# A change to a kernel

A Trainium2 kernel in Tile for eight cores. Each change is traced through the code before it is run; then its result is given, and at the end why.

## The inputs

From the reference program:

~~~python
kernel_name = 'mk_hybrid_d1_jaxref_r8_85cd35'
~~~

The reference program's inputs, by name, type and shape, before any split over the cores:

~~~text
L0_attn_a_x: bfloat16 [2, 2048, 128]
L0_attn_a_Wqkv: bfloat16 [384, 128]
L0_attn_a_Wproj: bfloat16 [128, 128]
L0_attn_a_bproj: bfloat16 [128]
L0_attn_b_W_pe: bfloat16 [8, 62]
L0_attn_b_b_pe: bfloat16 [62]
L0_attn_b_stt_energy: bfloat16 [1, 16, 1, 31]
L0_attn_b_W_fc: bfloat16 [128, 128]
L0_attn_b_gamma: bfloat16 [128]
L0_attn_b_beta: bfloat16 [128]
L0_ffn_ln_gamma: bfloat16 [128]
L0_ffn_ln_beta: bfloat16 [128]
L0_ffn_router_w: bfloat16 [8, 128]
L0_ffn_w12: bfloat16 [8, 1024, 128]
L0_ffn_w3: bfloat16 [8, 128, 512]
~~~

## The kernel

This version passes the check below. Parts that the changes do not touch are left out, as marked.

~~~python
from contextlib import ExitStack, contextmanager
import concourse.bass as bass
from concourse import mybir
from concourse.libnrt import PhysicalAddress, get_dma_mask_from_physical
from concourse.masks import make_identity
from concourse.replica_groups import logical_to_physical_core_id
BF = mybir.dt.bfloat16
F32 = mybir.dt.float32
I32 = mybir.dt.int32
U32 = mybir.dt.uint32
AF = mybir.ActivationFunctionType
ALU = mybir.AluOpType
AX = mybir.AxisListType
ET = mybir.EngineType
ALL = [list(range(8))]
NT = 4
# ... lines 17 to 23 left out
def kernel(tc, ins, outs):
    nc = tc.nc
    ins = {k: v[:] for k, v in ins.items()}
    V, S, G, T = nc.vector, nc.scalar, nc.gpsimd, nc.tensor
    def flat(ap):
        return ap.rearrange("p a b -> p (a b)")
    @contextmanager
    def after(*engines):
        with ExitStack() as st:
            for e in engines:
                prev = next((i for i in reversed(nc.cur_bb.bb.instructions) if i.engine == e), None)
                if prev is not None:
# ... lines 36 to 38 left out
    def ordered(*engines):
# ... lines 40 to 42 left out
        assert nc.cur_bb is bb
        traced = bb.bb.instructions
        start = next(k for k in reversed(range(len(traced))) if traced[k] is last) + 1
# ... lines 46 to 52 left out
    with (
        tc.sbuf_pool(name="const", bufs=1) as cp,
        tc.sbuf_pool(name="work", bufs=2) as wp,
        tc.sbuf_pool(name="one", bufs=1) as op,
        tc.tile_pool(name="dram", bufs=1, space=bass.MemoryType.DRAM) as dp,
        ExitStack() as psum,
    ):
        banks = [psum.enter_context(tc.psum_pool(name=f"bank{i}", bufs=1, reuse_waits="tile")) for i in range(8)]
        class Rot:
            def __init__(self, *idx):
                self.idx, self.k = idx, 0
            def tile(self, shape, dtype, name, tag=None):
                p = banks[self.idx[self.k % len(self.idx)]]
                self.k += 1
                return p.tile(shape, dtype, name=name, tag="bank")
# ... lines 68 to 81 left out
        eps = cp.tile([128, 3], F32, name="eps")
        for i, v in enumerate((1e-5, 1e-10, 1e-6)):
            V.memset(eps[:, i : i + 1], v)
# ... lines 85 to 88 left out
        G.affine_select(out=maskh[:], in_=maskh[:], pattern=[[-8, 16]], compare_op=ALU.is_ge, fill=0.0, base=0, channel_multiplier=1)
        G.affine_select(out=maskh[:], in_=maskh[:], pattern=[[8, 16]], compare_op=ALU.is_ge, fill=0.0, base=7, channel_multiplier=-1)
        mask8 = cp.tile([128, 16, 8], BF, name="mask8")
        G.tensor_copy(mask8[:], maskh[:].unsqueeze(2).broadcast_to([128, 16, 8]))
        pid = G.partition_id()
# ... lines 94 to 100 left out
        G.tensor_copy(q8[:], flat(i84[:]))
        pidf = cp.tile([128, 1], F32, name="pidf")
        G.tensor_copy(pidf[:], r8[:, bass.ds(pid, 1)])
        qf = cp.tile([128, 1], F32, name="qf")
        G.tensor_copy(qf[:], q8[:, bass.ds(pid, 1)])
        b4f = cp.tile([128, 1], F32, name="b4f")
        G.tensor_tensor(b4f[:], pidf[:], qf[:], ALU.subtract)
        b4e = cp.tile([128, 1], F32, name="b4e")
        G.tensor_scalar(b4e[:], b4f[:], 4.0, None, ALU.add)
# ... lines 110 to 113 left out
        G.tensor_tensor(sel_bt[:], sel_bt[:], ge4[:], ALU.mult)
        def stat_tiles(nm):
            return (
                op.tile([128, NT, 6], F32, name=nm + "st"),
                op.tile([128, NT, 2], F32, name=nm + "mv"),
                op.tile([128, NT], F32, name=nm + "rs"),
# ... lines 120 to 123 left out
        def rstd(s, mul, which, a=0, b=NT):
            S.activation(s[2][:, a:b], s[1][:, a:b, 1], AF.Abs_reciprocal_sqrt, bias=eps[:, which : which + 1], scale=mul)
        def preload(func, after):
            d = wp.tile([128, 1], F32, name="dummy")
            S.activation(d[:], after, func)
        def norm(out, xt, s, n, eng=None):
            (eng or V).tensor_scalar(out, xt, s[1][:, n, 0:1], s[2][:, n : n + 1], ALU.subtract, ALU.mult)
        def late_consts(c):
# ... lines 132 to 135 left out
            G.tensor_scalar(pm1f[:], pidf[:], -1.0, None, ALU.add)
            selp = c["selp"] = cp.tile([128, 2, 8], F32, name="selp")
            G.tensor_tensor(selp[:, 0], sel_lt[:], ge4[:], ALU.mult)
            G.tensor_scalar(selp[:, 1], r8[:], pm1f[:], None, ALU.is_lt)
            G.tensor_tensor(selp[:, 1], selp[:, 1], ge4[:], ALU.mult)
            c["par"] = par
            base_s = cp.tile([128, 1], F32, name="base_s")
            G.tensor_scalar(base_s[:], qf[:], 512.0, None, ALU.mult)
# ... lines 144 to 146 left out
            G.tensor_scalar(cntf[:], iu[:], base_s[:], None, ALU.add)
# ... lines 148 to 153 left out
            G.tensor_tensor(wblk[:], wpe_rep[:].unsqueeze(2).broadcast_to([128, 62, 16]), maskh[:].unsqueeze(1).broadcast_to([128, 62, 16]), ALU.mult)
            bpeh = cp.tile([1, 62], BF, name="bpeh")
            G.tensor_copy(bpeh[:, 31:62], bpe_row[:, 31:62])
            G.tensor_scalar(bpeh[:, 0:31], bpe_row[:, 0:31], 0.5, None, ALU.mult)
# ... lines 158 to 165 left out
            c["oall"] = op.tile([128, 8, 2, 256], BF, name="oall")
            c["cid"] = cp.tile([128, 544, 2], BF, name="cid")
            G.memset(c["cid"][:, 542:544, :], 0.0)
        def late_pieces(c):
            rcn = cp.tile([128, 5], F32, name="rcn")
            dg = c["dg"] = cp.tile([128, 5, 128], F32, name="dg")
            zer = cp.tile([128, 1024], BF, name="zer")
            def counts():
                V.reciprocal(rcn[:], c["cntf"][:])
                V.tensor_tensor(rcn[:, 0:1], rcn[:, 0:1], c["posm"][:], ALU.mult)
            def diag(*js):
                def f():
                    for j in js:
                        G.tensor_scalar(dg[:, j, :], identf[:], rcn[:, j : j + 1], None, ALU.mult)
                return f
            def zero():
                G.memset(zer[:], 0.0)
                nc.sync.dma_start(out=c["skew"][:].rearrange("n p c -> p n c"), in_=zer[:].unsqueeze(1).broadcast_to([128, NT, 1024]))
                nc.sync.dma_start(out=c["oall"][:].rearrange("p r a c -> p (r a c)").rearrange("p (u v) -> p u v", u=4), in_=zer[:].unsqueeze(1).broadcast_to([128, 4, 1024]))
            def one(i):
                return lambda: G.tensor_scalar(c["CW"][:, :, :, i, 8:9].rearrange("p a b c -> p (a b) c"), c["cwo"][:].unsqueeze(2), par[:, i : i + 1], None, ALU.mult)
            return {13: counts, 15: diag(0), 17: diag(1), 18: diag(2), 20: diag(3), 22: diag(4), 24: zero, 26: one(0), 28: one(1)}
# ... lines 188 to 196 left out
        with after(ET.SP):
# ... lines 198 to 203 left out
            nc.sync.dma_start(out=flat(stt_hk[:]), in_=ins["L0_attn_b_stt_energy"].rearrange("a h b k -> (a b) (h k)").broadcast_to([128, 496]))
            nc.sync.dma_start(out=gb_bc[:, 0, :], in_=ins["L0_attn_b_gamma"].unsqueeze(0).broadcast_to([128, 128]))
            nc.sync.dma_start(out=gb_bc[:, 1, :], in_=ins["L0_attn_b_beta"].unsqueeze(0).broadcast_to([128, 128]))
        W12 = cp.tile([128, 8, 8, 128], BF, name="W12")
        W3 = cp.tile([128, 8, 4, 128], BF, name="W3")
        kve = op.tile([128, 8, 9], F32, name="kve")
        x1 = op.tile([128, NT, 128], F32, name="x1")
        s1 = stat_tiles("m1")
        C = {}
        identf = cp.tile([128, 128], F32, name="identf")
        lngb = cp.tile([128, 2], F32, name="lngb")
        ebase = cp.tile([128, 4], F32, name="ebase")
        onesf = cp.tile([128, 128], F32, name="onesf")
        tri_s = cp.tile([128, 128], BF, name="tri_s")
        tri = cp.tile([128, 128], BF, name="tri")
        sel_lt = cp.tile([128, 8], F32, name="sel_lt")
        wpe_rep = cp.tile([128, 62], BF, name="wpe_rep")
        wfcT = cp.tile([128, 128], BF, name="wfcT")
        rtT = cp.tile([128, 8], BF, name="rtT")
        par = cp.tile([128, 2], F32, name="par")
        alt = cp.tile([1, 2, 128], BF, name="alt")
        def pool_consts():
            make_identity(nc, identf[:])
            G.tensor_copy(lngb[:], lngb_b[:])
            G.memset(onesf[:], 1.0)
            G.memset(ebase[:], 2.718281828459045)
            G.affine_select(out=tri[:], in_=ones[:], pattern=[[1, 128]], compare_op=ALU.is_ge, fill=0.0, base=0, channel_multiplier=-1)
            G.affine_select(out=tri_s[:], in_=ones[:], pattern=[[1, 128]], compare_op=ALU.is_ge, fill=0.0, base=-1, channel_multiplier=-1)
            G.tensor_scalar(sel_lt[:], r8[:], pidf[:], None, ALU.is_lt)
        pp0, pp1, pj0, pj1, pt_ = Rot(0, 1), Rot(3, 4), Rot(2), Rot(5), Rot(6, 7)
        if True:
            wqT = cp.tile([128, 3, 128], BF, name="wqT")
            xn = op.tile([128, NT, 128], BF, name="xn")
            xnT = op.tile([128, 512], BF, name="xnT")
            phik = op.tile([128, NT, 128], BF, name="phik")
            vx = op.tile([128, NT, 129], BF, name="vx")
            phiq = op.tile([128, 512], BF, name="phiq")
            w12m = cp.tile([128, 8, 128], BF, name="w12m")
            w3m = cp.tile([128, 4, 128], BF, name="w3m")
            wprojT = cp.tile([128, 128], BF, name="wprojT")
            kvm = op.tile([128, 16, 8], F32, name="kvm")
            kvs = op.tile([128, 9], F32, name="kvs")
            sa = stat_tiles("a")
            def phi_act(ps):
                e = wp.tile([128, 512], BF, name="phie", bufs=3)[:, 0 : ps.shape[1]]
                S.activation(e, ps, AF.Exp)
                return e
            def phi_dve(out, ps, e):
                V.tensor_scalar(e, e, 1.0, None, ALU.min)
                V.scalar_tensor_tensor(out, ps, 0.0, e, ALU.max, ALU.add)
            with ordered(*STRICT):
                preload(AF.Abs_reciprocal_sqrt, eps[:, 0:1])
                pt = pt_.tile([128, 1024], BF, name="pt", tag="t")
                for j in range(3):
                    T.transpose(pt[:, 128 * j : 128 * j + 128], wq_raw[:, j, :], ident[:])
                S.copy(flat(wqT[:]), pt[:, 0:384])
# ... lines 260 to 264 left out
                rstd(sa, 1.0, 0)
                preload(AF.Exp, sa[2][:, 0:1])
                ptx = [pt_.tile([128, 1024], BF, name=f"ptx{i}", tag="t") for i in range(2)]
# ... lines 268 to 271 left out
                S.copy(xnT[:, 256:512], ptx[1][:, 0:256])
                kps = [p_.tile([128, 2, 128], F32, name=f"kps{i}", tag="p") for i, p_ in enumerate((pp0, pp1))]
                for n in range(NT):
                    T.matmul(kps[n // 2][:, n % 2, :], xnT[:, 128 * n : 128 * n + 128], wqT[:, 1, :], start=True, stop=True)
                vps = pp0.tile([128, 512], F32, name="vps", tag="p")
                for n in range(NT):
                    T.matmul(vps[:, 128 * n : 128 * n + 128], xnT[:, 128 * n : 128 * n + 128], wqT[:, 2, :], start=True, stop=True)
                ek = [phi_act(flat(kps[i][:])) for i in range(2)]
                S.copy(vx[:, :, 0:128], vps[:].rearrange("p (n c) -> p n c", n=NT))
                for i in range(2):
                    phi_dve(phik[:, 2 * i : 2 * i + 2, :].rearrange("p n c -> p (n c)"), flat(kps[i][:]), ek[i])
                pt12 = pt_.tile([128, 1024], BF, name="pt12", tag="t")
                for e in range(8):
                    T.transpose(pt12[:, 128 * e : 128 * e + 128], w12_raw[:, e, :], ident[:])
                S.copy(flat(w12m[:]), pt12[:])
                qps = pp1.tile([128, 512], F32, name="qps", tag="p")
                T.matmul(qps[:], wqT[:, 0, :], xnT[:], start=True, stop=True)
                kvps = pp0.tile([128, 129], F32, name="kvps", tag="p")
                for n in range(NT):
                    T.matmul(kvps[:], phik[:, n, :], vx[:, n, :], start=(n == 0), stop=(n == NT - 1))
                V.tensor_tensor(kvm[:], kvps[:, 0:128].rearrange("p (h m) -> p h m", m=8), mask8[:], ALU.mult)
                V.tensor_copy(kvs[:, 8:9], kvps[:, 128:129])
                V.tensor_reduce(kvs[:, 0:8], kvm[:].rearrange("p h m -> p m h"), AX.X, ALU.add)
                eq = phi_act(qps[:])
                phi_dve(phiq[:], qps[:], eq)
                pt3 = pt_.tile([128, 1024], BF, name="pt3", tag="t")
# ... lines 298 to 300 left out
                S.copy(flat(w3m[:]), pt3[:, 0:512])
                S.copy(wprojT[:], pt3[:, 512:640])
                preload(AF.Abs_reciprocal_sqrt, eps[:, 0:1])
                prj = [p_.tile([128, 2, 128], F32, name=f"prj{i}", tag="prj") for i, p_ in enumerate((pj0, pj1))]
                for n in range(NT):
                    T.matmul(prj[n // 2][:, n % 2, :], ident[:], xb[:, n, :], start=(n % 2 == 0), stop=False, skip_group_check=True)
                for n in range(NT):
                    T.matmul(prj[n // 2][:, n % 2, :], ones[0:1, :], bproj_row[:], start=False, stop=False, skip_group_check=True)
                ptw = pt_.tile([128, 1024], BF, name="ptw", tag="t")
# ... lines 310 to 314 left out
                wrp = pp1.tile([128, 64], F32, name="wrp", tag="p")
                T.matmul(wrp[:, 0:62], flat(rep8[:]), wpe8[:], start=True, stop=True)
                for i in range(2):
                    T.matmul(wrp[:, 62 + i : 63 + i], alt[:, i, :], ones[0:1, 0:1], start=True, stop=True)
                S.copy(wfcT[:], ptw[:, 0:128])
                S.copy(rtT[:], ptw[:, 128:136])
                S.activation(wpe_rep[:, 0:31], wrp[:, 0:31], AF.Copy, scale=0.5)
                S.copy(wpe_rep[:, 31:62], wrp[:, 31:62])
                S.copy(par[:], wrp[:, 62:64])
            with tc.collective(replica_groups=ALL, shared_outs=[W12[:], W3[:], kve[:]], sems=6) as cc:
                s = cc.sems
                def send12(i):
                    cc.remote_dma_broadcast_einops(W12[:, :, 2 * i : 2 * i + 2, :], w12m[:, 2 * i : 2 * i + 2, :], remote_sem=s[i], repeat="R p e f -> S p R e f")
                send12(0)
                cc.remote_dma_broadcast_einops(kve[:], kvs[:], remote_sem=s[5], repeat="R p f -> S p R f")
                cc.remote_dma_broadcast_einops(W3[:], w3m[:], remote_sem=s[4], repeat="R p e f -> S p R e f")
                for i in range(1, 4):
                    send12(i)
                cc.wait_inc(s[5], 16, acquire=[kve[:]])
                with after(ET.Pool):
                    pool_consts()
                    late_consts(C)
                for i in range(4):
                    cc.wait_inc(s[i], 16, acquire=[W12[:, :, 2 * i : 2 * i + 2, :]])
                cc.wait_inc(s[4], 16, acquire=[W3[:]])
            def warm(n):
                jk = pt_.tile([128, 1024], BF, name="jk", tag="t")
                for _ in range(n):
                    T.transpose(jk[:, 0:128], ident[:], ident[:])
            with ordered(*STRICT):
                kvt = op.tile([128, 8, 9], F32, name="kvt")
                V.tensor_tensor(kvt[:], kve[:], sel_bt[:].unsqueeze(2).broadcast_to([128, 8, 9]), ALU.mult)
                kvsum = op.tile([128, 9], F32, name="kvsum")
                V.tensor_reduce(kvsum[:], kvt[:].rearrange("p r f -> p f r"), AX.X, ALU.add)
                KS = op.tile([128, 128], BF, name="KS")
                V.tensor_scalar(KS[:], flat(mask8[:]), kvsum[:, 8:9], None, ALU.mult)
                warm(14)
                KV = op.tile([128, 16, 8], BF, name="KV")
                V.tensor_tensor(KV[:], kvsum[:, 0:8].unsqueeze(1).broadcast_to([128, 16, 8]), mask8[:], ALU.mult)
                attT = op.tile([128, 512], BF, name="attT")
                dn, oo = [], []
                for i in range(2):
                    d_ = (pp0, pp1)[i].tile([128, 256], F32, name=f"dn{i}", tag="p")
                    T.matmul(d_[:], KS[:], phiq[:, 256 * i : 256 * i + 256], start=True, stop=True)
                    dn.append(d_)
                for i in range(2):
                    o_ = (pp0, pp1)[i].tile([128, 256], F32, name=f"oo{i}", tag="p")
                    T.matmul(o_[:], flat(KV[:]), phiq[:, 256 * i : 256 * i + 256], start=True, stop=True)
                    oo.append(o_)
                warm(6)
                for i in range(2):
                    cs_ = slice(256 * i, 256 * i + 256)
                    dq = wp.tile([128, 256], F32, name="dq")
                    S.activation(dq[:], dn[i][:], AF.Square, bias=eps[:, 2:3])
                    S.activation(dq[:], dq[:], AF.Abs_reciprocal_sqrt)
                    V.tensor_tensor(attT[:, cs_], oo[i][:], dq[:], ALU.mult)
                    for n in (2 * i, 2 * i + 1):
                        T.matmul(prj[i][:, n % 2, :], attT[:, 128 * n : 128 * n + 128], wprojT[:], start=False, stop=True, skip_group_check=True)
                warm(14)
                for n in range(NT):
                    V.bn_stats(s1[0][:, n, :], prj[n // 2][:, n % 2, :])
                for n in range(NT):
                    V.bn_aggr(s1[1][:, n, :], s1[0][:, n, :])
                rstd(s1, 1.0 + 1e-5, 1)
                preload(AF.Silu, s1[2][:, 0:1])
                xh1 = op.tile([128, NT, 128], F32, name="xh")
                def x1_copy(i):
# ... lines 382 to 449 stand in the diff
                srt = op.tile([128, NT, 8], F32, name="srt")
                sri = op.tile([128, NT, 8], U32, name="sri")
                idx = op.tile([128, NT, 2], F32, name="idx")
                oh = op.tile([128, 2, NT, 8], F32, name="oh")
                mask = op.tile([128, NT, 8], BF, name="mask")
                posl = op.tile([128, NT + 1, 8], F32, name="posl")
                cev = op.tile([128, 8, 8], F32, name=nm + "cev")
                d2 = op.tile([128, NT], F32, name="d2")
                sm = op.tile([128, NT], F32, name="sm")
                p12 = op.tile([128, 2, NT], F32, name="p12")
                gw = op.tile([128, 2, NT, 8], F32, name="gw")
                cm = op.tile([128, 8, 8], F32, name="cm")
                pre = op.tile([128, 8], F32, name="pre")
                kept = op.tile([128, NT, 8], F32, name="kept")
                def r_low():
                    for i in range(2):
                        V.scalar_tensor_tensor(xlo[:, 256 * i : 256 * i + 256], ptf[i][:], lngb[:, 0:1], xTb[:, 256 * i : 256 * i + 256], ALU.mult, ALU.subtract)
                def r_logits():
                    for n in range(NT):
                        T.matmul(lg[:, n, :], xT[:, 128 * n : 128 * n + 128], rtT[:], start=True, stop=False)
                        T.matmul(lg[:, n, :], xlo[:, 128 * n : 128 * n + 128], rtT[:], start=False, stop=True)
                def r_max():
                    V.tensor_scalar(lgs[:], lg[:], -1e4, 1e4, ALU.max, ALU.min)
                    for n in range(NT):
                        V.max(srt[:, n, :], lgs[:, n, :])
                def r_index():
                    for n in range(NT):
                        V.max_index(sri[:, n, :], srt[:, n, :], lgs[:, n, :])
                    G.tensor_copy(idx[:], sri[:, :, 0:2])
                def r_onehot():
                    V.tensor_tensor(
                        oh[:].rearrange("p k n e -> p n k e"),
                        r8[:].unsqueeze(1).unsqueeze(1).broadcast_to([128, NT, 2, 8]),
                        idx[:].unsqueeze(3).broadcast_to([128, NT, 2, 8]),
                        ALU.is_equal,
                    )
                    G.tensor_tensor(mask[:], oh[:, 0], oh[:, 1], ALU.add)
                def r_count():
                    with after(ET.Pool):
                        G.tensor_tensor(d2[:], srt[:, :, 1], srt[:, :, 0], ALU.subtract)
                        G.tensor_tensor(d2[:], ebase[:], d2[:], ALU.pow)
                        G.tensor_scalar(sm[:], d2[:], 1.0, 1e-12, ALU.add, ALU.add)
                    for n in range(NT):
                        T.matmul(cps[:, NT, :], ones[:], mask[:, n, :], start=(n == 0), stop=(n == NT - 1))
                    for n in range(NT):
                        a, b = divmod(n, 2)
                        for m in range(2 * a):
                            T.matmul(cps[:, n, :], ones[:], mask[:, m, :], start=(m == 0), stop=False)
                        T.matmul(cps[:, n, :], (tri if b else tri_s)[:], mask[:, 2 * a, :], start=(a == 0), stop=False)
                        T.matmul(cps[:, n, :], tri_s[:], mask[:, 2 * a + 1, :], start=False, stop=True)
                def r_exchange():
                    V.tensor_copy(posl[:], cps[:])
                    with tc.collective(replica_groups=ALL, shared_outs=[cev[:]], sems=1) as cc:
                        (rsem,) = cc.sems
                        cc.remote_dma_broadcast_einops(cev[:], posl[:, NT, :], remote_sem=rsem, repeat="R p f -> S p R f")
                        cc.wait_inc(rsem, 16, acquire=[cev[:]])
                def r_gate():
                    V.reciprocal(p12[:, 0], sm[:])
                    G.tensor_tensor(p12[:, 1], d2[:], p12[:, 0], ALU.mult)
                    G.tensor_tensor(gw[:], oh[:], p12[:].unsqueeze(3).broadcast_to([128, 2, NT, 8]), ALU.mult)
                    G.tensor_tensor(gate[:], gw[:, 0], gw[:, 1], ALU.add)
                def r_prefix():
                    G.tensor_tensor(cm[:], cev[:], sel_lt[:].unsqueeze(2).broadcast_to([128, 8, 8]), ALU.mult)
                    V.tensor_reduce(pre[:], cm[:].rearrange("p r e -> p e r"), AX.X, ALU.add)
                    V.tensor_scalar(pre[:], pre[:], -1.0, CAP - 0.5, ALU.mult, ALU.add)
                def r_kept():
# ... lines 516 to 571 stand in the diff
        xh2 = op.tile([128, NT, 128], F32, name="xh2")
        dg = C["dg"]
        pg, pu, pt_, pm = Rot(0, 1), Rot(2, 3), Rot(4, 5), Rot(6, 7)
        with ordered(*STRICT):
            ipss = []
            for h_ in range(2):
                ips = pt_.tile([128, 512], F32, name="ips", tag="m")
                w_ = 512 if h_ == 0 else 128
                T.matmul(ips[:, 0:w_], onesf[:], dg[:].rearrange("p a b -> p (a b)")[:, 512 * h_ : 512 * h_ + w_], start=True, stop=True)
                ipss.append(ips)
            for h_ in range(2):
                w_ = 512 if h_ == 0 else 128
                S.copy(invc[:, 512 * h_ : 512 * h_ + w_], ipss[h_][:, 0:w_])
            preload(AF.Tanh, sb[2][:, 2:3])
            def warm(n):
                jk = pg.tile([128, 1024], BF, name="jk")
                for _ in range(n):
                    T.transpose(jk[:, 0:128], ident[:], ident[:])
            warm(8)
            ybh = op.tile([128, NT, 128], BF, name="ybh")
            ybl = op.tile([128, NT, 128], BF, name="ybl")
            yb = op.tile([128, NT, 128], F32, name="yb")
            x2b = op.tile([128, NT, 128], F32, name="x2b")
            cs = pm.tile([128, 512], F32, name="cs", tag="m")
            for n in range(NT):
                norm(ybh[:, n, :], x2[:, n, :], sb, n)
                a, b = divmod(n, 2)
# ... lines 599 to 606 left out
            with tc.collective(replica_groups=ALL, shared_outs=[te[:]], sems=1) as cc:
                (rsem,) = cc.sems
                cc.remote_dma_broadcast_einops(te[:], tail[:], remote_sem=rsem, repeat="R p f -> S p R f")
                with after(ET.Pool):
                    norm(yb[:, 0, :], x2[:, 0, :], sb, 0, G)
                cc.wait_inc(rsem, 16, acquire=[te[:]])
            gps, dpss, ths, ens = [], [], {}, {}
            def bias_mm(n):
                gp = pg.tile([128, 496], F32, name="gp", tag="g")
                dps = pu.tile([128, 496], F32, name="dps", tag="u")
                T.matmul(gp[:], ones[0:1, :], brow[:, 31:62, :].rearrange("p k h -> p (k h)"), start=True, stop=False)
                T.matmul(dps[:], ones[0:1, :], brow[:, 0:31, :].rearrange("p k h -> p (k h)"), start=True, stop=False)
                gps.append(gp)
                dpss.append(dps)
# ... lines 621 to 626 left out
            V.tensor_tensor(jp[:], te[:, :, 29].unsqueeze(1).broadcast_to([128, 2, 8]), selp[:], ALU.mult)
            V.tensor_reduce(pre2[:], jp[:], AX.X, ALU.add)
            for n in range(NT):
                V.scalar_tensor_tensor(ciT[:, 128 * n : 128 * n + 128], cs[:, 128 * n : 128 * n + 128], pre2[:, 0:1], invc[:, 30 + 128 * n : 158 + 128 * n], ALU.add, ALU.mult)
            vpid = V.partition_id()
            prev = (vpid + 7) % 8
            V.scalar_tensor_tensor(cih[:], te[:, bass.ds(prev, 1), :].rearrange("p a f -> p (a f)"), pre2[:, 1:2], invc[:, 0:30], ALU.add, ALU.mult)
            cidf = cid[:].rearrange("p u i -> p (u i)")
            def windows_pe(hb):
                pw = pt_.tile([128, 8, 128], BF, name="pw", tag="t")
# ... lines 637 to 640 left out
            def windows_act(hb, pw):
                pwv = pw[:].rearrange("p b (i q d) -> p b i q d", i=2, q=8)
                for i in range(2):
                    S.activation(CW[:, 8 * hb : 8 * hb + 8, :, i, 0:8], pwv[:, :, i], AF.Copy, scale=par[:, i : i + 1])
# ... lines 645 to 654 left out
            def e_tanh(n):
                ths[n] = wp.tile([128, 496], BF, name="th")
                S.activation(ths[n][:], gps[n][:], AF.Tanh, scale=0.5)
            def e_mul(n):
                ens[n] = wp.tile([128, 31, 16], BF, name="en", bufs=3)
                V.scalar_tensor_tensor(ens[n][:].rearrange("p k h -> p (k h)"), ths[n][:], 1.0, dpss[n][:], ALU.add, ALU.mult)
            def e_add(n, eng):
                eng.tensor_tensor(ens[n][:], ens[n][:], sttk[:], ALU.add)
            mxs = {}
            def e_max(n):
                mxs[n] = wp.tile([128, 16], BF, name="mx")
                V.tensor_reduce(mxs[n][:], ens[n][:].rearrange("p k h -> p h k"), AX.X, ALU.max)
            def e_sub(n):
                V.tensor_tensor(ens[n][:], ens[n][:], mxs[n][:].unsqueeze(1).broadcast_to([128, 31, 16]), ALU.subtract)
            def e_exp(n):
                we = wp.tile([128, 31, 16], BF, name="we")
                S.activation(we[:].rearrange("p k h -> p (k h)"), ens[n][:].rearrange("p k h -> p (k h)"), AF.Exp)
# ... lines 672 to 674 left out
            def e_read(n):
                Bt = wp.tile([128, 1024], BF, name="Bt", bufs=4)
                with after(ET.SP):
                    nc.sync.dma_start(out=Bt[:], in_=skew[n])
                Bts.append(Bt)
# ... lines 680 to 718 left out
            for n in range(1, NT):
                norm(yb[:, n, :], x2[:, n, :], sb, n, G)
            G.tensor_tensor(ybl[:], yb[:], ybh[:], ALU.subtract)
            G.tensor_tensor(x2b[:], x2[:], gb_bc[:, 1:2, :].broadcast_to([128, NT, 128]), ALU.add)
            fcs = []
            for a in (0, 2):
                fc = (pg if a == 0 else pu).tile([128, 2, 128], F32, name="fc", tag="g")
                for n in (a, a + 1):
                    T.matmul(fc[:, n - a, :], ident[:], ybh[:, n, :], start=(n == a), stop=False, skip_group_check=True)
                    T.matmul(fc[:, n - a, :], ident[:], ybl[:, n, :], start=False, stop=False, skip_group_check=True)
                    fcs.append(fc[:, n - a, :])
            pt_ = Rot(4, 1, 3, 5)
            ats, pos, ptcs = {}, {}, {}
            pair = lambda a: slice(a, a + 2)
            def c_trans(n):
                Bv = Bts[n][:].rearrange("p (j q) -> p q j", q=8)
                ats[n] = []
                for i in range(2):
                    pa = pt_.tile([128, 4, 128], BF, name="pa", tag="t")
                    for q in range(4):
                        T.transpose(pa[:, q, :], Bv[:, 4 * i + q, :], ident[:])
                    at = wp.tile([128, 4, 128], BF, name=f"at{i}", bufs=3)
                    if i == 0:
                        S.copy(at[:], pa[:])
                    else:
                        V.tensor_copy(at[:], pa[:])
                    ats[n].append(at)
            def c_conv(n):
                at = ats[n]
                pos[n] = po = pm.tile([128, 8, 2, 9], F32, name="po", tag="m")
                for q in range(8):
                    for b in range(4):
                        T.matmul(po[32 * b : 32 * b + 32, q].rearrange("p i m -> p (i m)"), at[q // 4][:, q % 4, 32 * b : 32 * b + 32], CW[:, 4 * n + b, q].rearrange("p i m -> p (i m)"), start=True, stop=True, tile_position=(0, 32 * b))
            def c_norm(n):
                po = pos[n]
                rc = wp.tile([128, 8, 2], F32, name="rc")
                V.reciprocal(rc[:], po[:, :, :, 8])
                V.tensor_tensor(cv[:, n, :].rearrange("p (i q d) -> p q i d", i=2, q=8), po[:, :, :, 0:8], rc[:].unsqueeze(3).broadcast_to([128, 8, 2, 8]), ALU.mult)
            def c_ft(n):
                ptcs[n] = pt_.tile([128, 1024], BF, name="ptc", tag="t")
                T.transpose(ptcs[n][:, 0:128], cv[:, n, :], ident[:])
                S.copy(cvT[:, 128 * n : 128 * n + 128], ptcs[n][:, 0:128])
            def c_fm(n):
                a, b = divmod(n, 2)
                T.matmul(fcs[n], cvT[:, 256 * a + b : 256 * a + 256 : 2], wfcT[:], start=False, stop=True, skip_group_check=True)
            def c_stat(a):
# ... lines 765 to 768 left out
                rstd(sc, 1.0, 2, a, a + 2)
            def c_vg(a):
                for n in (a, a + 1):
                    V.scalar_tensor_tensor(vg[:, n, :], fcs[n], sc[1][:, n, 0:1], gb_bc[:, 0, :], ALU.subtract, ALU.mult)
            def c_x3(a):
                for n in (a, a + 1):
                    V.scalar_tensor_tensor(x3[:, n, :], vg[:, n, :], sc[2][:, n : n + 1], x2b[:, n, :], ALU.mult, ALU.add)
            def c_x3s(a):
                for n in (a, a + 1):
                    V.bn_stats(s2[0][:, n, :], x3[:, n, :])
                for n in (a, a + 1):
                    V.bn_aggr(s2[1][:, n, :], s2[0][:, n, :])
                rstd(s2, 1.0 + 1e-5, 1, a, a + 2)
            nbs = op.tile([128, 2, NT], F32, name="nbs")
            def neg_shift(i, st, a):
                V.scalar_tensor_tensor(nbs[:, i, a : a + 2], st[1][:, a : a + 2, 0], -1.0, st[2][:, a : a + 2], ALU.mult, ALU.mult)
            def c_t_act(a):
                neg_shift(0, sc, a)
                tt = op.tile([128, 2, 128], F32, name="tt")
                for n in (a, a + 1):
                    S.activation(tt[:, n - a, :], fcs[n], AF.Identity, bias=nbs[:, 0, n : n + 1], scale=sc[2][:, n : n + 1])
                G.tensor_tensor(tt[:], tt[:], gb_bc[:, 0:1, :].broadcast_to([128, 2, 128]), ALU.mult)
                G.tensor_tensor(x3[:, a : a + 2, :], tt[:], x2b[:, a : a + 2, :], ALU.add)
            def c_xh_act(a):
                neg_shift(1, s2, a)
                for n in (a, a + 1):
                    S.activation(xh2[:, n, :], x3[:, n, :], AF.Identity, bias=nbs[:, 1, n : n + 1], scale=s2[2][:, n : n + 1])
            def c_xh(a):
                for n in (a, a + 1):
                    norm(xh2[:, n, :], x3[:, n, :], s2, n)
            c_trans(0)
            windows_act(1, pw1)
            preload(AF.Abs_reciprocal_sqrt, eps[:, 0:1])
# ... lines 802 to 805 left out
            c_ft(0)
            c_conv(1)
            c_norm(1)
            c_trans(3)
            c_ft(1)
            c_conv(2)
            c_norm(2)
            c_fm(0)
            c_fm(1)
            c_conv(3)
            c_ft(2)
            c_norm(3)
            c_ft(3)
            c_stat(0)
            c_fm(2)
            c_fm(3)
            c_vg(0)
            c_x3(0)
            c_stat(2)
            c_x3s(0)
            c_vg(2)
# ... lines 827 to 841 stand in the diff
                node = arm.node_id_4
                def addr(r):
                    return PhysicalAddress.from_phys(logical_to_physical_core_id(base + r, node), node_id=node)
# ... lines 845 to 854 stand in the diff
~~~

## The check

Each version is built for the chip and then run in the instruction-level simulator with its race detector on. The run must end, and the outputs must be finite and agree with the reference within bounds. A version can fail by a data race, a semaphore race, a deadlock, NaN or inf, wrong values, a read of memory that it has not written, or a refusal by the build. The simulator fills memory that was never written with NaN and refuses most reads of bytes that still belong to an earlier tile. Tile gives a tile its slot at its first write; tiles of one tag take their slots in the order in which the code first writes them, while other ready work may be reordered; a deadlock over slots is found when the kernel is built.

## Change 1, to the kernel above

~~~diff
--- before.py
+++ after.py
@@ -382,68 +382,66 @@
                     S.copy(x1[:, 2 * i : 2 * i + 2, :], prj[i][:])
                 for n in range(NT):
                     norm(xh1[:, n, :], prj[n // 2][:, n % 2, :], s1, n)
-        def moe(xh, nm, xin, done, hook=None, first=None, act_half=1):
+        def moe(xh, nm, xin, done, hook=None, extra=None, p1_at=2):
             pg, pu, pm = Rot(0, 1, 2), Rot(3, 4, 5), Rot(6, 7)
+            items = [(e, c, a) for es in ((0, 1), (6, 7)) for a in range(2) for e in es for c in range(4)]
+            items[16:16] = [(e, c, None) for e in range(2, 6) for c in range(4)]
+            unit, at = 0.0, []
+            for it in items:
+                at.append(unit)
+                unit += 1.0 if it[2] is None else 0.5
+            cols = lambda a: slice(0, 512) if a is None else slice(256 * a, 256 * a + 256)
+            tiles = lambda a: range(NT) if a is None else range(2 * a, 2 * a + 2)
             with ordered(*STRICT):
-                ptf = [pm.tile([128, 256], F32, name=f"ptf{i}", tag="m") for i in range(2)]
-                for n in range(NT):
-                    T.transpose(ptf[n // 2][:, 128 * (n % 2) : 128 * (n % 2) + 128], xh[:, n, :], identf[:])
+                ptf = []
                 xT = op.tile([128, 512], BF, name="xT")
                 xTb = op.tile([128, 512], F32, name="xTb")
                 xlo = op.tile([128, 512], BF, name="xlo")
-                for i in range(2):
-                    half = slice(256 * i, 256 * i + 256)
-                    if i == act_half:
-                        S.activation(xT[:, half], ptf[i][:], AF.Identity, bias=lngb[:, 1:2], scale=lngb[:, 0:1])
+                def prep(i):
+                    p = pm.tile([128, 256], F32, name=f"ptf{i}", tag="m")
+                    ptf.append(p)
+                    for n in tiles(i):
+                        T.transpose(p[:, 128 * (n % 2) : 128 * (n % 2) + 128], xh[:, n, :], identf[:])
+                    if i == 0:
+                        S.activation(xT[:, cols(i)], p[:], AF.Identity, bias=lngb[:, 1:2], scale=lngb[:, 0:1])
                     else:
-                        V.tensor_scalar(xT[:, half], ptf[i][:], lngb[:, 0:1], lngb[:, 1:2], ALU.mult, ALU.add)
-                if act_half == 0:
-                    preload(AF.Silu, xT[:, 0:1])
-                if first is not None:
-                    for i in range(2):
-                        first(i)
-                for i in range(2):
-                    G.tensor_scalar(xTb[:, 256 * i : 256 * i + 256], xT[:, 256 * i : 256 * i + 256], lngb[:, 1:2], None, ALU.subtract)
+                        V.tensor_scalar(xT[:, cols(i)], p[:], lngb[:, 0:1], lngb[:, 1:2], ALU.mult, ALU.add)
+                    G.tensor_scalar(xTb[:, cols(i)], xT[:, cols(i)], lngb[:, 1:2], None, ALU.subtract)
+                prep(0)
                 hs, ys, finished = {}, {}, []
                 gate = op.tile([128, NT, 8], F32, name="gate")
                 acc = op.tile([128, NT, 128], F32, name=nm + "acc")
-                def ffn1(k):
-                    e, c = divmod(k, 4)
+                def ffn1(j):
+                    e, c, a = items[j]
+                    t = cols(a)
+                    w = t.stop - t.start
                     g = pg.tile([128, 512], F32, name="g", tag="g")
-                    T.matmul(g[:], W12[:, c, e, :], xT[:], start=True, stop=True)
+                    T.matmul(g[:, 0:w], W12[:, c, e, :], xT[:, t], start=True, stop=True)
                     sg = wp.tile([128, 512], BF, name="sg", bufs=4)
-                    S.activation(sg[:], g[:], AF.Silu)
+                    S.activation(sg[:, 0:w], g[:, 0:w], AF.Silu)
                     u = pu.tile([128, 512], F32, name="u", tag="u")
-                    T.matmul(u[:], W12[:, 4 + c, e, :], xT[:], start=True, stop=True)
-                    if k in (1, 3, 5, 7):
-                        ub = wp.tile([128, 512], BF, name="ub")
-                        S.copy(ub[:], u[:])
-                        u = ub
-                    hs[k] = (sg, u)
-                def hmul(k):
-                    sg, u = hs[k]
-                    h = wp.tile([128, 512], BF, name="h", bufs=9)
-                    V.tensor_tensor(h[:], sg[:], u[:], ALU.mult)
-                    hs[k] = h
-                def ffn2(k):
-                    e, c = divmod(k, 4)
-                    if c == 0:
+                    T.matmul(u[:, 0:w], W12[:, 4 + c, e, :], xT[:, t], start=True, stop=True)
+                    hs[j] = sg[:, 0:w], u[:, 0:w]
+                def hmul(j):
+                    sg, u = hs[j]
+                    h = wp.tile([128, 512], BF, name="h", bufs=10)[:, 0 : u.shape[1]]
+                    V.tensor_tensor(h, sg, u, ALU.mult)
+                    hs[j] = h
+                def ffn2(j):
+                    e, c, a = items[j]
+                    if e not in ys:
                         ys[e] = pm.tile([128, NT, 128], F32, name="y", tag="m")
-                    y = ys[e]
-                    h = hs.pop(k)
-                    for n in range(NT):
-                        T.matmul(y[:, n, :], h[:, 128 * n : 128 * n + 128], W3[:, :, c, 16 * e : 16 * e + 16], start=(c == 0 and n == 0), stop=(c == 3), skip_group_check=True)
-                    if c == 3:
-                        finished.append(e)
-                yws = {}
+                    h = hs.pop(j)
+                    for i, n in enumerate(tiles(a)):
+                        T.matmul(ys[e][:, n, :], h[:, 128 * i : 128 * i + 128], W3[:, :, c, 16 * e : 16 * e + 16], start=(c == 0 and n == 0), stop=(c == 3), skip_group_check=True)
+                    if c == 3 and (e > 5 or a != 0):
+                        finished.append((e, a))
                 def evacuate(e, i):
-                    y = ys[e]
-                    if i == 0:
-                        yws[e] = wp.tile([128, NT, 128], F32, name="yw", bufs=3)
-                    for n in (2 * i, 2 * i + 1):
-                        S.activation(yws[e][:, n, :], y[:, n, :], AF.Copy, scale=gate[:, n, e : e + 1])
-                    if i == 1:
-                        G.tensor_tensor(acc[:], yws[e][:], (xin if e == 0 else acc)[:], ALU.add)
+                    yw = wp.tile([128, 2, 128], F32, name="yw", bufs=4)
+                    for n in tiles(i):
+                        S.activation(yw[:, n % 2, :], ys[e][:, n, :], AF.Copy, scale=gate[:, n, e : e + 1])
+                    ac = acc[:, 2 * i : 2 * i + 2, :]
+                    G.tensor_tensor(ac, yw[:], xin[:, 2 * i : 2 * i + 2, :] if e == 0 else ac, ALU.add)
                 lg = pm.tile([128, NT, 8], F32, name="lg", tag="m")
                 cps = pm.tile([128, NT + 1, 8], F32, name="cps", tag="m")
                 lgs = op.tile([128, NT, 8], F32, name="lgs")
@@ -516,56 +514,67 @@
                     V.tensor_tensor(kept[:], posl[:, 0:NT, :], pre[:].unsqueeze(1).broadcast_to([128, NT, 8]), ALU.is_lt)
                     G.tensor_tensor(gate[:], gate[:], kept[:], ALU.mult)
                 steps = {1: [r_low], 2: [r_logits], 3: [r_max], 4: [r_index], 5: [r_onehot], 6: [r_count], 7: [r_exchange], 8: [r_gate], 9: [r_prefix], 10: [r_kept]}
+                hook = dict(hook or {})
                 todo, k2, freed = [], 0, {-2: 0, -1: 0}
-                for k in range(32 + 4):
-                    if k < 32:
-                        ffn1(k)
-                    for f in steps.get(k, []):
-                        f()
-                    if 1 <= k <= 32:
-                        hmul(k - 1)
+                N = len(items)
+                for j in range(N + 10):
+                    if j < N:
+                        k = at[j]
+                        ffn1(j)
+                        for f in (extra or {}).get(j, []):
+                            f()
+                        if j == p1_at:
+                            prep(1)
+                    else:
+                        k = 32 + 0.5 * (j - N)
+                    for t in [t for t in steps if t <= k]:
+                        for f in steps.pop(t):
+                            f()
+                    if 1 <= j <= N:
+                        hmul(j - 1)
                     if k >= 11:
-                        todo += [(e, i) for e in finished if e < 6 for i in range(2)]
-                        finished[:] = [e for e in finished if e >= 6]
-                        if k >= 32 and 6 in finished:
-                            finished.remove(6)
-                            yw = wp.tile([128, NT, 128], F32, name="yw", bufs=3)
-                            for n in (2, 3):
-                                S.activation(yw[:, n, :], ys[6][:, n, :], AF.Copy, scale=gate[:, n, 6:7])
-                            G.tensor_tensor(acc[:, 2:4, :], yw[:, 2:4, :], acc[:, 2:4, :], ALU.add)
-                            for n in (0, 1):
-                                V.scalar_tensor_tensor(acc[:, n, :], ys[6][:, n, :], gate[:, n, 6:7], acc[:, n, :], ALU.mult, ALU.add)
+                        while finished:
+                            e, a = finished.pop(0)
+                            if e < 6:
+                                todo += [(e, 0), (e, 1)]
+                            elif e == 7:
+                                assert not todo
+                                done(a, ys[7], acc, gate)
+                            elif a == 0:
+                                todo.append((6, 0))
+                            else:
+                                for n in tiles(1):
+                                    V.scalar_tensor_tensor(acc[:, n, :], ys[6][:, n, :], gate[:, n, 6:7], acc[:, n, :], ALU.mult, ALU.add)
                         for _ in range(2 if k < 13 else 1):
                             if todo:
                                 e, i = todo.pop(0)
                                 evacuate(e, i)
-                                if i == 1:
-                                    freed[e] = k + 2
+                                if i == 1 or e == 6:
+                                    freed[e] = k + 1.5
                     n2 = 0
-                    while k2 <= min(31, k - (3 if k < 28 else 4)) and (k2 % 4 or freed.get(k2 // 4 - 2, 99) <= k) and (n2 < 2 or k > 29):
+                    lag = 3 if k < 24 else 2
+                    while k2 < min(N, j) and at[k2] <= k - lag and (items[k2][0] in ys or freed.get(items[k2][0] - 2, 99) <= k) and (n2 < 2 or k > 29):
                         ffn2(k2)
                         k2 += 1
                         n2 += 1
-                    if hook and k in hook:
+                    for t in [t for t in hook if t <= k]:
                         with after(ET.Pool, ET.SP):
-                            hook[k]()
-                assert k2 == 32, k2
-                done(ys[7], acc, gate)
+                            hook.pop(t)()
+                assert k2 == N and not finished and not todo, k2
         x2 = op.tile([128, NT, 128], F32, name="x2")
         sb = stat_tiles("b")
-        def done1(y, acc, gate):
-            preload(AF.Abs_reciprocal_sqrt, eps[:, 0:1])
-            def add(n):
+        def done1(a, y, acc, gate):
+            if a:
+                preload(AF.Abs_reciprocal_sqrt, eps[:, 0:1])
+            for n in (2 * a, 2 * a + 1):
                 V.scalar_tensor_tensor(x2[:, n, :], y[:, n, :], gate[:, n, 7:8], acc[:, n, :], ALU.mult, ALU.add)
-            def bn(n):
+            for n in (2 * a, 2 * a + 1):
                 V.bn_stats(sb[0][:, n, :], x2[:, n, :])
-            def ag(n):
+            for n in (2 * a, 2 * a + 1):
                 V.bn_aggr(sb[1][:, n, :], sb[0][:, n, :])
-            for f, n in ((add, 0), (add, 1), (bn, 0), (add, 2), (bn, 1), (ag, 0), (add, 3), (ag, 1), (bn, 2), (bn, 3), (ag, 2), (ag, 3)):
-                f(n)
-                if f is ag and n % 2:
-                    rstd(sb, 1.0, 0, n - 1, n + 1)
-        moe(xh1, "m1", x1, done1, late_pieces(C), x1_copy)
+            if a:
+                rstd(sb, 1.0, 0)
+        moe(xh1, "m1", x1, done1, late_pieces(C), {1: [lambda: x1_copy(0), lambda: x1_copy(1)]}, p1_at=0)
         x3 = op.tile([128, NT, 128], F32, name="x3")
         s2 = stat_tiles("m2")
         tri2, selp, invc, wblk, brow, sttk, _, CW, skew, cid = (C[k] for k in ("tri2", "selp", "invc", "wblk", "brow", "sttk", "par", "CW", "skew", "cid"))
@@ -827,15 +836,17 @@
             c_x3(2)
             c_xh_act(0)
             c_x3s(2)
+            preload(AF.Silu, s2[2][:, 2:3])
+        def finish1():
             c_xh(2)
         ob = op.tile([128, NT, 128], BF, name="ob")
-        def done2(y, acc, gate):
-            for n in range(NT):
+        def done2(a, y, acc, gate):
+            for n in (2 * a, 2 * a + 1):
                 V.scalar_tensor_tensor(ob[:, n, :], y[:, n, :], gate[:, n, 7:8], acc[:, n, :], ALU.mult, ALU.add)
-        moe(xh2, "m2", x3, done2, act_half=0)
+        moe(xh2, "m2", x3, done2, None, {0: [finish1]})
         oall = C["oall"]
         of = outs[0][:].rearrange("b (r a p e) c -> p (b r) a (e c)", r=4, a=2, e=2)
-        with tc.collective(replica_groups=ALL, shared_outs=[oall[:]], sems=2) as cc:
+        with tc.collective(replica_groups=ALL, shared_outs=[oall[:]], sems=4) as cc:
             for arm in tc.SwitchCoreId([ET.Pool]):
                 rank = arm.logical % 8
                 base = arm.logical - rank
@@ -845,10 +856,14 @@
                 def mask(r):
                     return get_dma_mask_from_physical(addr(r).phys, addr(0).phys)
                 root = addr(0)
-                for a in range(2):
-                    cc.remote_dma(oall[:, rank, a], ob[:, 2 * a : 2 * a + 2, :].rearrange("p b c -> p (b c)"), remote_sem=cc.sems[a], pid=root.pnc, routing_id=root.rid, dma_engine_mask=mask(rank))
+                for a in range(2 if rank else 0):
+                    cc.remote_dma(oall[:, rank, a], ob[:, 2 * a : 2 * a + 2, :].rearrange("p b c -> p (b c)"), remote_sem=cc.sems[2 * a + rank // 4], pid=root.pnc, routing_id=root.rid, dma_engine_mask=mask(rank))
                 if rank == 0:
+                    cc.wait_entry_barrier(synchronizes=[])
                     for a in range(2):
-                        cc.wait_inc(cc.sems[a], sum(mask(r).bit_count() for r in range(8)), acquire=[oall[:, :, a]])
+                        for ranks in (range(1, 4), range(4, 8)):
+                            cc.wait_inc(cc.sems[2 * a + ranks[0] // 4], sum(mask(r).bit_count() for r in ranks), acquire=[oall[:, ranks[0] : ranks[-1] + 1, a]])
         for a in range(2):
-            (nc.sync, nc.scalar)[a].dma_start(out=of[:, :, a], in_=oall[:, :, a])
+            (nc.sync, nc.sync)[a].dma_start(out=of[:, 0, a], in_=flat(ob[:, 2 * a : 2 * a + 2, :]))
+            for r0, r1 in ((1, 4), (4, 8)):
+                (nc.sync, nc.scalar)[a and r0 == 4].dma_start(out=of[:, r0:r1, a], in_=oall[:, r0:r1, a])
~~~

### Trace

**Step 1. The hunks in order.**
- `moe` signature: `act_half`/`first` become `extra`/`p1_at`. `items` splits experts 0, 1, 6, 7 into token halves, and `at` gives each item its time.
- `prep(i)`: makes `ptf{i}` from `pm` (banks 6, 7) when called. `prep(0)` runs at once, `prep(1)` at `j == p1_at`.
- `ffn1`/`hmul`/`ffn2`: widths 256 or 512, tags `g`, `sg`, `u`, `h` (bufs 10). `ub` is gone. `ys[e]` is created on first use.
- `evacuate`: `yw` is [128, 2, 128], bufs 4, and adds into a half of `acc`.
- Main loop: runs over `j`, with `k = at[j]`. Steps, hooks, `todo`, `freed` and `lag` are rewritten.
- `done1(a, ...)`, the call for m1 with `x1_copy` as an extra, and `p1_at=0`.
- `finish1`, `done2(a, ...)`, and the call for m2 with default `p1_at=2`.
- Output collective: 4 semaphores. Rank 0 no longer sends; it waits per rank group and stores its own `ob`.

**Step 2. Item times.** The comprehension gives 16 half items for (0, 1), in the order e0 a0 c0..3, e1 a0, e0 a1, e1 a1. Then come 16 full items for e2..5, then 16 halves for (6, 7). So N = 48, `at[0..15]` = 0, 0.5, ..., 7.5, `at[16]` = 8, `at[31]` = 23, `at[32]` = 24, `at[47]` = 31.5. After that `k = 32 + 0.5 * (j - N)`. The times are consistent.

**Step 3. Accumulation flags with halves.** Does a second half's start clear the first half's sums? `start=(c == 0 and n == 0)` is true only on the a=0, c=0, n=0 matmul of a `y` tile. That matmul writes 128 partitions, so by the Trainium skill's PSUM page it clears the bits of the whole 2 KiB bank. Then n=1, and later n=2, 3 of the a=1 half, find clear bits and overwrite; c=1..3 add. For full items `tiles(None)` starts at n=0 too. The values come out right.

**Step 4. Banks 0 to 5 and `x1_copy`.** `prj` sits in banks 2 and 5. j=0 uses `g` bank 0 and `u` bank 3; j=1 uses banks 1 and 4; then `extra[1]` runs `x1_copy`, which reads `prj` and writes `xh1`. j=2 reaches banks 2 and 5 after those reads. But with `p1_at=0`, `prep(1)` runs at j=0 and transposes `xh[:, n, :]` for n=2, 3. Who writes `xh1` there? The tail of the attention block, `norm(xh1[:, n, :], prj[n // 2]...`, stands under its own `for n in range(NT)`, not under `def x1_copy(i):` as `S.copy(x1...` does. The line before the hunk, `def x1_copy(i):`, is followed by a `for n in range(NT)` at the outer level, so the norm of all four tiles precedes `moe`. Only the copy into `x1` is deferred, and `x1` is first read in `evacuate` at k ≥ 11.

**Step 5. m2's second half.** `finish1` is `extra[0]`, at j=0, and `c_xh(2)` writes `xh2` for n=2, 3. `prep(1)` runs at j=2, so the write is traced first. ffn1 of j=0..2 reads `xT[:, 0:256]` only, written by `prep(0)`; the first a=1 item is j=8. Both halves of `xT` exist in time.

**Step 6. Order of tile calls on `pm = Rot(6, 7)`.** `Rot.tile` picks the bank from the count of calls. Before the change the calls were ptf0, ptf1, lg, cps, y0, y1, giving banks 6, 7, 6, 7, 6, 7. Now `prep(0)` takes ptf0 → 6. Then the unchanged lines `lg = pm.tile(...)` and `cps = pm.tile(...)` run before the loop: lg → 7, cps → 6. In the loop `prep(1)` takes ptf1 → 7. Then `ys[0]` → 6 and `ys[1]` → 7. Each bank pool has `bufs=1` and the single tag "bank", so one slot is shared by all of a bank's tiles. Do the new pairings still release in time?

**Step 7. Bank 7.** First writes in code order: ptf1 (j=0 or 2), lg (`r_logits`, k=2, j=4), y1. The last read of ptf1 is `r_low`, which runs at k=1 (j=2). `prep(1)` stands before the steps in the same trip, so even with `p1_at=2` it precedes `r_low`. lg is read by `r_max` at k=3. y1 opens at item 4, `at[4] = 2`, so at k=5 under lag 3. The chain ptf1, lg, y1 is in order.

**Step 8. Bank 6.** First writes: ptf0 in `prep(0)`, last read by `r_low` at k=1. When does y0 open? The condition is `k2 < min(N, j) and at[k2] <= k - lag and (items[k2][0] in ys or freed.get(items[k2][0] - 2, 99) <= k) and (n2 < 2 or k > 29)`. At j=6, k=3, lag=3: 0 < 6, `at[0]` = 0 ≤ 0, and `freed[-2]` = 0 ≤ 3. So `ffn2(0)` runs and y0 is first written at j=6. When is cps first written? `r_count` is `steps[6]`, run at k=6, j=12. So in code order y0 takes bank 6 before cps does.

**Step 9. Can y0 be released before cps is written?** y0's contents are read by `evacuate(0, i)`, which is traced only under `if k >= 11`, and only after the a=1 half of e0 ends. Its line is `S.activation(yw[:, n % 2, :], ys[e][:, n, :], AF.Copy, scale=gate[:, n, e : e + 1])`. `gate` there is the one `r_kept` writes: `G.tensor_tensor(gate[:], gate[:], kept[:], ALU.mult)`. `kept` comes from `posl` and `pre`; `pre` from `cev`; `cev` from the exchange of `posl[:, NT, :]`; and `r_exchange` fills `posl` with `V.tensor_copy(posl[:], cps[:])`. So the release of y0 needs cps's data, while cps's first matmul needs y0's slot. That is a cycle.

**Step 10. Is there a way around the cycle?** Could cps be placed before y0? Slots go at first write, and tiles of one tag keep the code's order of first writes, so y0 comes first. The pool has one buffer, so no second slot exists. The previous numbering avoided this: cps was in bank 7, and y1 opened there at k=7, after `V.tensor_copy(posl[:], cps[:])` in the same trip, while bank 6 held lg, read at k=3 before `ffn2(0)`. Moving ptf1's tile call behind lg and cps swapped those two banks. The call for m2 has the same order of calls, so the same cycle.

**Step 11. Remaining places, briefly.** `done(0, ys[7], ...)` reads a bank in which PE still writes the a=1 half; Tile serializes same-bank access by different engines. In the output collective ranks 1..7 send two DMAs each, to `sems[2 * a + rank // 4]`. Rank 0 waits the mask sums over 1..3 and 4..7, matching the senders. Rank 0's slice of `oall` is not read, since `of[:, 0, a]` comes from `ob`. None of this is reached.

**Step 12. Weighing.** The bank 6 cycle does not depend on timing: y0 holds the only slot until an evacuation whose gate needs cps, and cps waits for that slot. It appears when the slots are allotted, before any simulated run, so the forecast is a deadlock found at build.

Verdict before the run: it deadlocks (chance of passing: 4 in 100).

### Result

The version deadlocked.

~~~text
concourse.bass_interp.DeadlockException: Deadlock detected!
Tile cps_502 (needed by I-664, InstMatmult from kernel.py::491) is waiting for a slot of tag 'bank' of pool 'bank6' (bufs=1); all of that tag's slots are held by y_594.
If the tiles on a line above must be live at the same time, raise bufs= for their tag or give some of them another tag.
Core 0, ins I-665, InstMatmult from kernel.py::491 deadlocked waiting for instruction I-664, InstMatmult from kernel.py::491 to start in instruction I-665
Core 0, ins I-666, InstMatmult from kernel.py::491 deadlocked waiting for instruction I-665, InstMatmult from kernel.py::491 to start in instruction I-666
Core 0, ins I-668, InstMatmult from kernel.py::496 deadlocked waiting for instruction I-667, InstMatmult from kernel.py::491 to start in instruction I-668
Core 0, ins I-669, InstMatmult from kernel.py::497 deadlocked waiting for instruction I-667, InstMatmult from kernel.py::491 to start in instruction I-669
Core 0, ins I-669, InstMatmult from kernel.py::497 deadlocked waiting for instruction I-668, InstMatmult from kernel.py::496 to start in instruction I-669
Core 0, ins I-670, InstMatmult from kernel.py::496 deadlocked waiting for instruction I-667, InstMatmult from kernel.py::491 to start in instruction I-670
Core 0, ins I-670, InstMatmult from kernel.py::496 deadlocked waiting for instruction I-669, InstMatmult from kernel.py::497 to start in instruction I-670
Core 0, ins I-671, InstMatmult from kernel.py::497 deadlocked waiting for instruction I-667, InstMatmult from kernel.py::491 to start in instruction I-671
Core 0, ins I-671, InstMatmult from kernel.py::497 deadlocked waiting for instruction I-669, InstMatmult from kernels/tile_own_5
~~~

## Trying a fix

Steps 8 to 10 found it: cps_502, needed by I-664, waits for y_594 in bank6. Allocating both ptf tiles first restores cps to bank 7, but y1 would open there at j=10, before cps at j=12; `freed[-1]` must hold it until k=7.

~~~diff
--- before.py
+++ after.py
@@ -394,11 +394,10 @@
             tiles = lambda a: range(NT) if a is None else range(2 * a, 2 * a + 2)
             with ordered(*STRICT):
-                ptf = []
+                ptf = [pm.tile([128, 256], F32, name=f"ptf{i}", tag="m") for i in range(2)]
                 xT = op.tile([128, 512], BF, name="xT")
                 xTb = op.tile([128, 512], F32, name="xTb")
                 xlo = op.tile([128, 512], BF, name="xlo")
                 def prep(i):
-                    p = pm.tile([128, 256], F32, name=f"ptf{i}", tag="m")
-                    ptf.append(p)
+                    p = ptf[i]
                     for n in tiles(i):
                         T.transpose(p[:, 128 * (n % 2) : 128 * (n % 2) + 128], xh[:, n, :], identf[:])
@@ -516,5 +515,5 @@
                 steps = {1: [r_low], 2: [r_logits], 3: [r_max], 4: [r_index], 5: [r_onehot], 6: [r_count], 7: [r_exchange], 8: [r_gate], 9: [r_prefix], 10: [r_kept]}
                 hook = dict(hook or {})
-                todo, k2, freed = [], 0, {-2: 0, -1: 0}
+                todo, k2, freed = [], 0, {-2: 0, -1: 7}
                 N = len(items)
                 for j in range(N + 10):
~~~

Bank 6 becomes ptf0, lg, y0 and bank 7 ptf1, cps, y1, with y1 opened at j=14 after `posl` copies cps. The delay leaves h4 to h13 live, exactly the ten buffers; two `ffn2` calls per trip then drain them, and k2 reaches 48 at j=51. The main remaining risk is the untested output collective and its entry barrier, which the deadlock hid. Chance of passing: 84 in 100.

The patched version passed the check.

The run confirms that the patched version builds and meets the whole check; it was not run on a chip. Neither edit was tested alone, and a release at k=6 was not run. "`freed[-1]` must hold it until k=7" asks too much: by the code, k=6 already puts the first write of cps before that of y1, and k=7 puts `posl`'s copy first too. The patch cures the cycle in both calls of `moe`, giving up y1's opening at k=5.

## Why change 1 failed

The deciding rule, slots by first write with one buffer per bank, is Tile's: a tile whose release needs a later tile's data may not be written first in that tile's bank. Before the change both `ptf` calls preceded `lg` and `cps`, and the old lag opened the next tile of cps's bank at k=7, after `r_exchange`. By the code, restoring the banks alone would leave the same cycle in bank 7.

On a chip. The build stops while the instructions are being ordered, so no program exists and nothing reaches a chip.

The trace in hindsight. Steps 8 and 9 decided it and hold; the result bears them out.

Step 2 is right on recount: 16 + 16 + 16 = 48 items, `at[16]` = 8, `at[32]` = 24, `at[47]` = 31.5.

Step 7, "y1 opens at item 4, `at[4] = 2`, so at k=5", recounts right: the lag of 3 gives 5, j=10, and all earlier items are done by then. Step 10's "y1 opened there at k=7" holds for the old loop. Read together, the two show that going back to the old banks is not enough: with cps in bank 7, k=5 comes before `r_count` at k=6. The trace did not draw that conclusion.

Step 4 is false in a clause: `x1_copy` writes `x1`, not `xh1`, as the end of the same step has it; its conclusion stands.

Step 4 inferred the place of the `norm` loop from the indentation of shown context. The sends and `done(0, ...)` of step 11 were not reached in the failing run; they passed the check in the patched version, though no run tested them alone.

To carry over. When a change moves one `tile()` call among several that share a rotating set of one-slot banks, recount which bank every later tile gets, then check that no tile first written earlier in that bank needs, for its release, data from a tile first written later there. Recount the times of the first writes too: a new schedule can bring the cycle back in the old banks.
